# A change to a kernel

A Trainium2 kernel in raw Bass. Each change is traced through the code before it is run; then its result is given, and at the end why.

## The inputs

From the reference program:

~~~python
kernel_name = 'mk_adj_preln_d4_adj_256_5be0ea'
~~~

The reference program's inputs, by name, type and shape:

~~~text
x: float32 [4096, 256]
adj: int32 [4096, 4096]
L0_gnn_W: float32 [256, 256]
L0_gnn_a: float32 [4, 128]
L1_gnn_W: float32 [256, 256]
L1_gnn_a: float32 [512, 1]
L2_gnn_weights: float32 [4, 256, 64]
L2_gnn_biases: float32 [4, 64]
L2_gnn_phis: float32 [4, 128, 1]
L3_gnn_Wq: float32 [256, 256]
L3_gnn_bq: float32 [256]
L3_gnn_Wk: float32 [256, 256]
L3_gnn_bk: float32 [256]
L3_gnn_Wv: float32 [256, 256]
L3_gnn_bv: float32 [256]
~~~

## The kernel

This version passes the check below. Parts that the changes do not touch are left out, as marked.

~~~python
import concourse.bass as bass
from concourse import mybir
from contextlib import ExitStack
F32 = mybir.dt.float32
BF16 = mybir.dt.bfloat16
FP8 = mybir.dt.float8e4
I32 = mybir.dt.int32
I16 = mybir.dt.int16
ALU = mybir.AluOpType
ACT = mybir.ActivationFunctionType
AX = mybir.AxisListType.X
P = 128
N = 4096
D = 256
T = N // P
SLOTS = 24
EPS = 1e-5
GW = D + 8
REACH = 4900.0
DEEP = 5
PAST = 1e30
KS = (23, 14, 13, 12, 12, 11, 11, 10, 10, 10, 9, 9, 9, 9, 8, 8, 8, 8, 8, 7, 7, 7, 7, 6, 6, 6, 6, 5, 5, 5, 4, 3)
DOWN = tuple(range(T))
MIXED = (5, 6, 7, 8, 31, 28, 0, 11, 17, 29, 24, 10, 4, 9, 26, 18, 1, 3, 16, 14, 21, 13, 30, 2, 20, 12, 19, 27, 15, 25, 22, 23)
PAY = 2 * D + 8 + SLOTS
FLOATS = 30100
SPARED = 3
LAST = 14
AHEAD = 28
LATE = 4
SOON = 1 + P * (T - LATE)
EARLY = ((), (6,) * 4, (6,) * 4, (5,) * 4)
class Layer:
    def __init__(self, n, heads, slope, big, order):
        self.n, self.heads, self.slope, self.big, self.order = n, heads, slope, big, order
        self.hd = D // heads
        self.row = (D + 5, D + 2 + SLOTS // 2, D + 8, 2 * D)[n]
        self.slot = max(self.row, D + 8) if n < 3 else self.row
        self.at, self.after = [], []
LAYERS = [Layer(0, 4, 0.2, 1e30, DOWN), Layer(1, 1, 0.01, 9e15, DOWN), Layer(2, 4, 0.2, 1e9, DOWN),
          Layer(3, 4, None, None, MIXED)]
def lay_ring():
    spans, at = [], 0
    for L in LAYERS:
        for t in L.order:
            size = (KS[t] + 1) * L.slot + (D if L.n == 3 else 0)
            at = 0 if at + size > FLOATS else at
            past = [g + 1 for g, (a, b) in enumerate(spans) if a < at + size and b > at]
            L.after.append(max(past + [len(spans) - 7, 0]))
            L.at.append(at)
            spans.append((at, at + size))
            at += size
lay_ring()
def wide(ap, axis, n):
    a = ap.unsqueeze(axis)
    shape = list(a.shape)
    shape[axis] = n
    return a.to_broadcast(shape)
class Steps:
    def __init__(self, sem):
        self.sem, self.n = sem, 0
    def up(self):
        self.n += 1
        return self.n
def weight_loads(L, io, wx, bx, ab):
    out = []
    if L.n == 3:
        for j, w in enumerate("qkv"):
            out.append((wx[:, :, D * j:D * j + D], io["W" + w].rearrange("(k p) n -> p k n", p=P)))
            out.append((bx[0:1, D * j:D * j + D], io["b" + w].unsqueeze(0)))
        return out
    if L.n == 2:
        for k in range(2):
            out.append((wx[:, k, 0:D].rearrange("p (h f) -> p h f", h=4),
                        io["weights"][:, P * k:P * k + P, :].rearrange("h p f -> p h f")))
        out.append((bx[0:1, 0:D], io["biases"].rearrange("h f -> (h f)").unsqueeze(0)))
    else:
        out.append((wx[:, :, 0:D], io[f"W{L.n}"].rearrange("(k p) n -> p k n", p=P)))
    for s in range(2):
        if L.n == 0:
            v = io["a0"][:, 64 * s:64 * s + 64]
        elif L.n == 1:
            v = io["a1"][D * s:D * s + D, :].rearrange("n o -> o n")
        else:
            v = io["phis"][:, 64 * s:64 * s + 64, :].rearrange("h d o -> h (d o)")
        out.append((ab[:, s, :].rearrange("p (h d) -> p h d", h=L.heads), v.partition_broadcast(P)))
    return out
LOADS = (3, 3, 5, 6)
class Dense:
    def __init__(self, nc, ctx, own, io):
        self.io = io
        sem = lambda n: ctx.enter_context(nc.semaphore("g_" + n))
        self.load, self.store, self.made = sem("load"), sem("store"), sem("made")
        self.w_load, self.v_load = sem("w_load"), sem("v_load")
        self.vec, self.act, self.mat = sem("vec"), sem("act"), sem("mat")
        sb = lambda n, s, d=F32: own.enter_context(nc.sbuf_tensor("d_" + n, s, d))
        dr = lambda n, s: nc.dram_tensor("d_" + n, s, F32).ap()
        self.c16 = sb("c", [P, N])
        self.a16 = sb("a", [P, N])
        self.mk = sb("mk", [P, N])
        self.adj = sb("adj", [P, N], I32)
        self.srow = sb("srow", [P, N])
        self.cols = sb("cols", [P, N])
        self.v = sb("v", [P, T, D])
        self.kt = sb("kt", [P, 2, N])
        self.ident = sb("ident", [P, P])
        self.one = sb("one", [1, P])
        self.rowid = sb("rowid", [P, 1])
        self.rows_ = sb("rows", [P, T])
        self.wx = sb("wx", [P, 2, 3 * D])
        self.bx = sb("bx", [1, 3 * D])
        self.ab = sb("ab", [P, 2, D])
        self.x = sb("x", [P, D])
        self.h = sb("h", [P, D])
        self.hT = sb("hT", [P, 2, P])
        self.pr = sb("pr", [P, 3 * D])
        self.qT = sb("qT", [P, 2, P])
        self.y = sb("y", [P, D])
        self.st = sb("st", [P, 16])
        self.s = sb("s", [P, 4])
        self.xd = [io["x"]] + [dr(f"x{n}", [N, D]) for n in range(1, 4)] + [io["out"]]
        self.vd, self.hd = dr("vd", [N, D]), dr("hd", [N, D])
        self.sid, self.sjd = dr("sid", [N, 4]), dr("sjd", [4, N])
        self.qd, self.kd = dr("qd", [P, 2, N]), dr("kd", [P, 2, N])
        self.rd = dr("rd", [P, T])
    def parts(self, L):
        cols = 3 * D if L.n == 3 else D + 2 * L.heads
        return [(0, min(cols, 512), 1)] + ([(512, cols, 2)] if cols > 512 else [])
    def weight_steps(self, L):
        return 0 if L.n == 3 else (8 if L.n == 2 else 4)
    def project_steps(self, L):
        v = 6 + 1 + len(self.parts(L)) + (2 if L.n == 3 else 0)
        p = 1 + len(self.parts(L)) + (2 if L.n == 3 else 0)
        return v, p, {0: 3, 1: 4, 2: 3, 3: 3}[L.n]
    def mask_steps(self, L):
        return 9 if L.n == 3 else (3 if L.n == 2 else 2)
    def head_steps(self, L):
        return (8 if L.n == 3 else 3) + 2 + 8 + 2, (8 if L.n == 3 else 0) + 8 + 1
    def head_loads(self, L):
        return 0 if L.n == 3 else 1
    def attend_steps(self, L):
        v, p = self.head_steps(L)
        return (self.mask_steps(L) + 4 * v * (L.heads // 4) + (v if L.heads == 1 else 0) + self.end_steps(L),
                (8 if L.n == 3 else 0) + L.heads * p, L.heads + (1 if L.n == 0 else 0),
                1 + (1 if L.n in (2, 3) else 0) + (1 if L.n < 3 else 0) + L.heads * self.head_loads(L) + 1
                + (1 if L.n == 1 else 0))
    def end_steps(self, L):
        return {0: 3, 1: 2, 2: 1, 3: 1}[L.n]
    def gpsimd(self, e):
        e.memset(self.ident[:], 0.0).then_inc(self.made)
        e.wait_ge(self.made, 1)
        e.affine_select(out=self.ident[:], in_=self.ident[:], compare_op=ALU.not_equal, fill=1.0, base=0,
                        pattern=[[-1, P]], channel_multiplier=1).then_inc(self.made)
        e.memset(self.one[:], 1.0).then_inc(self.made)
        e.iota(self.rows_[:], [[P, T]], base=0, channel_multiplier=1,
               allow_small_or_imprecise_dtypes=True).then_inc(self.made)
        e.iota(self.cols[:], [[1, N]], base=0, channel_multiplier=0,
               allow_small_or_imprecise_dtypes=True).then_inc(self.made)
    def scalar(self, e):
# ... lines 160 to 165 left out
        for L in LAYERS:
# ... lines 167 to 170 left out
            with e.Fori(0, T) as i:
# ... lines 172 to 180 left out
                else:
                    H = L.heads
# ... lines 183 to 347 left out
    def tensor(self, e):
# ... lines 349 to 352 left out
        for L in LAYERS:
# ... lines 354 to 357 left out
            with e.Fori(0, T) as i:
# ... lines 359 to 363 left out
                for a, b, k in self.parts(L):
                    for c in range(2):
                        m = e.matmul(ps[k][:, 0:b - a], self.hT[:, c, :], self.wx[:, c, a:b], start=(c == 0),
                                     stop=(c == 1 and L.n < 2))
                    if L.n >= 2:
                        m = e.matmul(ps[k][:, 0:b - a], self.one[0:1, :], self.bx[0:1, a:b], start=False, stop=True)
# ... lines 370 to 416 left out
class Sparse:
    def __init__(self, nc, ctx, io, ps):
        self.io, self.ps = io, ps
        sem = lambda n: ctx.enter_context(nc.semaphore("s_" + n))
# ... lines 421 to 447 left out
        dr = lambda n, s, d=F32: nc.dram_tensor("s_" + n, s, d).ap()
# ... lines 449 to 452 left out
        def sb(n, s, d=F32, c=ctx):
            return c.enter_context(nc.sbuf_tensor("s_" + n, s, d))
# ... lines 455 to 492 left out
    def bank(self, b, a=0, n=512):
        return self.ps[:, 512 * b + a:512 * b + a + n]
    def rows(self, L, n):
        t = L.order[n]
        return self.ring[:, L.at[n]:L.at[n] + (KS[t] + 1) * L.slot].rearrange("p (k w) -> p k w", w=L.slot)
    def query(self, n):
        L = LAYERS[3]
        a = L.at[n] + (KS[L.order[n]] + 1) * L.slot
        return self.ring[:, a:a + D]
    def asked_for(self, n):
        return self.bank(4 if n % 2 == 0 else 6, 0, D)
    def total_y(self, n):
        return self.bank(2 + n % 2, 0, D)
    def landed(self, L, n):
        every = lambda M, c: sum(KS[M.order[m]] for m in range(c) if m % 8 == n % 8)
        return 16 * (sum(every(M, T) for M in LAYERS[0:L.n]) + every(L, n + 1))
    def own_landed(self, L, n):
        return 16 * ((4 * L.n + n // 8 + 1) if L.n < 3 else 12 + 2 * (n // 8 + 1))
    def units(self, l, n):
        return 16 + T * (l - 1) + n
    def norms(self, l, n):
        return 8 + T * (l - 1) + n
    def stored(self, l, n):
        return 128 * (l - 1) + (16 if l < 3 else 32) * (n // 4 + 1)
    def scores(self, L, n):
        k, H = KS[L.order[n]] + 1, L.heads
        part = lambda a: a[:, 0:k * H].rearrange("p (k h) -> p k h", h=H)
        return part(self.sc[:, n % 2, :]), part(self.bank(n % 2, 0, 96))
    def project_bank(self, n):
        return 7 if n % 2 == 0 else 5
    def sp_dma(self, e, out, src, sem):
        e.dma_start(out, src, allow_slow_non_contiguous=True).then_inc(sem, 16)
    def sp_weights(self, e, L):
        ab = self.tmp[:, 0, :].rearrange("p (s n) -> p s n", s=2)
        for out, src in weight_loads(L, self.io, self.wx, self.bx, ab):
            self.sp_dma(e, out, src, self.w_in)
    def sp_look(self, e):
# ... lines 530 to 533 left out
        for q in range(32):
            if q % 4 == 2 and q < 30:
                g = q // 4 + 1
                self.sp_dma(e, self.pay[:, 4 * g:4 * g + 4, 0:D], x[:, 4 * g:4 * g + 4, :], self.x_in[g])
# ... lines 538 to 555 left out
    def flag_i(self):
        return self.flag_t[0:1, :]
# ... lines 558 to 573 left out
    def sp_own(self, e, L, n):
# ... lines 575 to 582 left out
        if L.n == 0:
            self.sp_dma(e, g[:, k, 0:D + 8], self.pay_d[rows, D:2 * D + 8], self.own_in[n % 8])
        elif L.n == 3:
            self.sp_dma(e, g[:, k, :], self.tab_d[3][kept, :], self.own_in[n % 8])
            self.sp_dma(e, self.query(n), self.q_d[rows, :], self.own_in[n % 8])
# ... lines 588 to 627 left out
        e.wait_ge(self.made, 9)
        e.affine_select(out=incl[:, P:2 * P], in_=incl[:, 0:P], compare_op=ALU.is_gt, fill=-1.0, base=0,
                        pattern=[[1, P]], channel_multiplier=-1).then_inc(self.made)
        e.memset(self.past[:], 0.0).then_inc(self.made)
        e.wait_ge(self.made, 11)
        e.memset(self.past[0:1, D:D + 4], -PAST).then_inc(self.made)
        e.memset(self.past[0:1, D + 4:D + 5], 0.0).then_inc(self.made)
        e.iota(self.small[:, 0, :], [[P, T]], base=1, channel_multiplier=1,
               allow_small_or_imprecise_dtypes=True).then_inc(self.ruled)
        e.iota(self.ramp[:], [[-1, SLOTS], [0, T]], base=SLOTS, channel_multiplier=0,
               allow_small_or_imprecise_dtypes=True).then_inc(self.ruled)
        e.memset(self.eps[:], EPS).then_inc(self.ruled)
        for room in sorted(set(KS)):
            degrees = [d for d in range(1, SLOTS) if sum(k >= d for k in KS) == sum(k >= room for k in KS)]
            a, b = SLOTS - 1 - degrees[-1], SLOTS - degrees[0]
            e.memset(self.most[:, a:b], float(P * sum(k >= room for k in KS))).then_inc(self.ruled)
    def gp_send(self, e):
        e.wait_ge(self.ranked, 2)
        for t in range(T):
            if t % 4 == 0:
                e.wait_ge(self.picked, t // 4 + 1)
                e.wait_ge(self.tabbed, t + 4)
            e.indirect_dma_start(self.pay_d, bass.IndirectOffsetOnAxis(ap=self.rank_i[:, t:t + 1], axis=0),
                                 self.pay[:, t, :], None).then_inc(self.sent, 16)
    def gp_gather(self, e, L, n, a, b):
        t = L.order[n]
        g = self.rows(L, n)
        early = b < KS[t]
        if L.n == 0:
            e.wait_ge(self.listed, t // 8 + 1)
        if a == 0 and L.after[n]:
            e.wait_ge(self.agg, L.after[n])
        table = self.tab_d[L.n][0:SOON, :] if early else self.tab_d[L.n]
        for k in range(a, b):
            e.indirect_dma_start(g[:, k, 0:L.row], None, table,
                                 bass.IndirectOffsetOnAxis(ap=self.idx[:, t, k:k + 1], axis=0)).then_inc(self.gat[n % 8], 16)
    def gp_home(self, e, n):
        t = LAYERS[3].order[n]
        e.wait_ge(self.x_new, 3 * T + n + 1)
        e.indirect_dma_start(self.io["out"], bass.IndirectOffsetOnAxis(ap=self.home[:, t:t + 1], axis=0),
                             self.xs[:, t, :], None).then_inc(self.out, 16)
    def gp_layer(self, e, L):
        soon = len(EARLY[L.n])
        if L.n == 0:
            e.wait_ge(self.tab0_out, 16 * 5)
            e.wait_ge(self.rank_out, 16)
            e.wait_ge(self.past_out, 16 * 4)
        else:
            for j in range(4):
                e.wait_ge(self.tab_out[j], self.stored(L.n, T - LATE - 4 + j))
            if L.n == 1:
                e.wait_ge(self.lists_out, 16)
            for n in range(soon):
                if L.n == 1:
                    e.wait_ge(self.sorted, n + 1)
                self.gp_gather(e, L, n, 0, EARLY[L.n][n])
            for j in range(4):
                e.wait_ge(self.tab_out[j], self.stored(L.n, T - 4 + j))
            if L.n == 1:
                e.wait_ge(self.sorted, T)
        for n in range(T):
            self.gp_gather(e, L, n, EARLY[L.n][n] if n < soon else 0, KS[L.order[n]])
            if L.n == 3 and n >= 7:
                self.gp_home(e, n - 7)
        if L.n == 3:
            for n in range(T - 7, T):
                self.gp_home(e, n)
            e.wait_ge(self.out, 16 * T)
    def act_look(self, e):
        e.wait_ge(self.made, 3)
        e.activation(self.onesb[:], self.ones[:], ACT.Copy).then_inc(self.copied)
        e.wait_ge(self.shifted_w, 1)
        e.activation(self.bits[:, 0:8], self.bits_i[:].bitcast(F32), ACT.Copy).then_inc(self.copied)
        e.activation(self.bits[:, 8:9], self.ones[:, 0:1], ACT.Copy).then_inc(self.copied)
        e.wait_ge(self.made, 8)
        e.activation(self.wrow[:], self.wrow_f[:].rearrange("p r w -> p (r w)"), ACT.Copy).then_inc(self.copied)
        e.wait_ge(self.made, 10)
        e.activation(self.below[:], self.incl[:].rearrange("p d t -> p (d t)")[:, P:2 * P], ACT.Copy).then_inc(self.copied)
        for q in range(32):
            s, r, m = q // 4, q % 4, q // 2
            e.wait_ge(self.adj_in[r], 16 * (s + 1))
            if q >= 2:
                e.wait_ge(self.piled, q - 1)
            e.activation(self.a8[:, q % 2], self.adj[:, r], ACT.Copy, saturate=False).then_inc(self.conv)
            if r == 0:
                if s:
                    self.act_keys(e, s - 1)
                e.wait_ge(self.var_ok, s + 1)
                e.activation(self.st4[:, 36:40], self.st4[:, 32:36], ACT.Sqrt).then_inc(self.rooted)
                if m:
                    self.act_turned2(e, m - 1)
            elif r == 2:
                if m < LAST:
                    self.act_turned2(e, m - 1)
            else:
                if m and m - 1 < LAST:
                    self.act_rows2(e, m - 1)
                if m < LAST:
                    self.act_hidden2(e, m)
            if q == 19:
                w = self.wx[:, :, GW:GW + 2 * D]
                e.wait_ge(self.gw_in, 64)
                e.activation(w, w, ACT.Square).then_inc(self.squared)
                e.wait_ge(self.normsq, 1)
                e.activation(w[0:1, 0, :], self.bank(5)[0:1, :], ACT.Sqrt, scale=256.0).then_inc(self.rooted_w)
        self.act_keys(e, 7)
        for t in range(0, 2 * LAST, 7):
            self.act_table0(e, t, t + 7)
        for m in range(LAST, T // 2):
            self.act_hidden2(e, m)
            self.act_turned2(e, m)
            self.act_rows2(e, m)
        self.act_table0(e, 2 * LAST, T)
    def act_keys(self, e, s):
        words = self.ps[:, 0:2048].rearrange("p (j n) -> p j n", j=4)[:, :, 0:9 * T].rearrange("p j (r w) -> p j r w", w=9)
        e.wait_ge(self.piled, 4 * s + 4)
        if s >= 2:
            e.wait_ge(self.worded, s - 1)
        e.activation(self.piles[:, s % 2], words[:, :, :, 8], ACT.Copy).then_inc(self.keyed)
        e.activation(self.keys[:, s % 2].rearrange("p j (r w) -> p j r w", w=8), words[:, :, :, 0:8],
                     ACT.Copy).then_inc(self.keyed)
    def act_hidden2(self, e, m):
        st = self.st4
        e.wait_ge(self.normed, m // 2 + 1)
        e.wait_ge(self.turned, m)
        for j in range(2):
            t = 2 * m + j
            e.activation(self.hb[:, j, :], self.pay[:, t, 0:D], ACT.Relu, bias=st[:, 44 + t % 4:45 + t % 4],
                         scale=st[:, 40 + t % 4:41 + t % 4]).then_inc(self.hidden)
    def act_turned2(self, e, m):
        e.wait_ge(self.turned, m + 1)
        e.wait_ge(self.projected, 2 * m)
        e.activation(self.hT[:].rearrange("p j k m -> p (j k m)"), self.bank(6), ACT.Copy).then_inc(self.hT_ok)
    def act_rows2(self, e, m):
        for t in (2 * m, 2 * m + 1):
            e.wait_ge(self.projected, t + 1)
            e.activation(self.pay[:, t, D:2 * D + 8], self.bank(7, 0, D + 8), ACT.Copy).then_inc(self.tabbed)
    def act_table0(self, e, a, b):
        e.wait_ge(self.tabbed, b)
        e.dma_start(self.tab_d[0][0:N, :].rearrange("(t p) d -> p t d", p=P)[:, a:b, 0:D + 4],
                    self.pay[:, a:b, D:2 * D + 4], allow_slow_non_contiguous=True).then_inc(self.tab0_out, 16)
    def act_scale(self, e, l, n):
        st, a = self.stat[:, 16 * (n % 2):16 * (n % 2) + 16], self.as_
        e.wait_ge(self.var_ok, self.norms(l, n) + 1)
        e.activation(st[:, 8:9], st[:, 7:8], ACT.Ln, bias=self.eps[:]).then_inc(self.a)
        e.wait_ge(self.a, a.up())
        e.activation(st[:, 10:11], st[:, 8:9], ACT.Exp, scale=-0.5).then_inc(self.a)
        e.wait_ge(self.a, a.up())
        e.activation(st[:, 11:12], st[:, 12:13], ACT.Copy, scale=st[:, 10:11]).then_inc(self.a)
        e.wait_ge(self.a, a.up())
    def act_hidden(self, e, l, n):
        st = self.stat[:, 16 * (n % 2):16 * (n % 2) + 16]
        self.act_scale(e, l, n)
        if l == 1:
            if n >= 4:
                e.wait_ge(self.tab_out[n % 4], self.stored(1, n - 4))
            h = self.tb[:, n % 4, 0:D]
        else:
            e.wait_ge(self.turned, self.units(l, n) - 1)
            h = self.hb[:, n % 2, :]
        e.activation(h, self.xs[:, n, :], ACT.Relu, bias=st[:, 11:12], scale=st[:, 10:11]).then_inc(self.hidden)
    def act_turned(self, e, l, n):
        j = n % 2
        e.wait_ge(self.turned, self.units(l, n) + 1)
        e.wait_ge(self.projected, T * l + n - 1)
        if l == 3 and n > 1:
            e.wait_ge(self.q_proj, n - 1)
        e.activation(self.hT[:, j].rearrange("p k m -> p (k m)"), self.bank(6, 0, D), ACT.Copy).then_inc(self.hT_ok)
    def act_row(self, e, l, n):
        L = LAYERS[l]
        H = L.heads
        tb, o = self.tb[:, n % 4, :], self.bank(self.project_bank(n))
        rows, kept = slice(P * n, P * n + P), slice(P * n + 1, P * n + P + 1)
        e.wait_ge(self.projected, T * l + n + 1)
        if l > 1:
            e.wait_ge(self.tab_out[n % 4], self.stored(l, n - 4) if n >= 4 else self.stored(l - 1, 28 + n))
        if l == 1:
            e.activation(tb[:, D:D + 2], o[:, D:D + 2], ACT.Copy).then_inc(self.tabbed)
        elif l == 2:
            e.activation(tb[:, 0:D + 2 * H], o[:, 0:D + 2 * H], ACT.Copy).then_inc(self.tabbed)
        else:
            e.wait_ge(self.q_proj, n + 1)
            e.activation(tb[:, 2 * D:3 * D], self.bank(4, 0, D), ACT.Copy, scale=-0.125)
            e.activation(tb[:, 0:2 * D], o, ACT.Copy).then_inc(self.tabbed)
        e.wait_ge(self.tabbed, T * l + n + 1)
        if l < 3:
            e.dma_start(self.tab_d[l][kept, 0:D + 2 * H], tb[:, 0:D + 2 * H],
                        allow_slow_non_contiguous=True).then_inc(self.tab_out[n % 4], 16)
        else:
            e.dma_start(self.tab_d[3][kept, :], tb[:, 0:2 * D],
                        allow_slow_non_contiguous=True).then_inc(self.tab_out[n % 4], 16)
            e.dma_start(self.q_d[rows, :], tb[:, 2 * D:3 * D],
                        allow_slow_non_contiguous=True).then_inc(self.tab_out[n % 4], 16)
    def act_exp(self, e, L, n):
        s, p = self.scores(L, n)
        j = n % 2
        e.wait_ge(self.scored, T * L.n + n + 1)
        for h in range(L.heads):
            m = e.activation(p[:, :, h], s[:, :, h], ACT.Exp, bias=self.least[:, j, h:h + 1], scale=-1.0,
                             accum_out=self.total[:, j, h:h + 1])
        m.then_inc(self.p_ok)
    def act_below(self, e, n):
        em = self.em[:, n % 2, :]
        e.wait_ge(self.agg, n + 1)
        e.activation(em, self.total_y(n), ACT.Relu, scale=-1.0).then_inc(self.ex_in)
        e.wait_ge(self.ex_in, n + 1)
        e.activation(em, em, ACT.Exp, scale=-1.0).then_inc(self.ex_out)
    def act_asked(self, e, n):
        L = LAYERS[3]
        e.wait_ge(self.own_in[n % 8], self.own_landed(L, n))
        if n > 1:
            e.wait_ge(self.scored, 3 * T + n - 1)
        e.activation(self.asked_for(n), self.query(n), ACT.Copy).then_inc(self.asked)
    def act_spare(self, e, n):
        L = LAYERS[3]
        g, p = self.rows(L, n), self.few[:, n % 2]
        e.wait_ge(self.spare_ok, n + 1)
        for k in range(SPARED):
            for h in range(4):
                v = g[:, k, D + 64 * h:D + 64 * h + 64]
                m = e.activation(v, v, ACT.Copy, scale=p[:, k, h:h + 1])
        m.then_inc(self.spared)
    def act_layer(self, e, L):
        l = L.n + 1
        e.preload_act_table_set("natural_log_exp_and_others")
        if l == 1:
            e.wait_ge(self.ruled, 3 + len(set(KS)))
        if l == 4:
            self.act_asked(e, 0)
            self.act_asked(e, 1)
        for n in range(T):
            if l > 1 or n == 0 or n >= AHEAD:
                self.act_exp(e, L, n)
            if l == 1 and n + 1 < AHEAD:
                self.act_exp(e, L, n + 1)
            if l == 4:
                if n + 2 < T:
                    self.act_asked(e, n + 2)
                if n:
                    self.act_spare(e, n - 1)
                continue
            if n and l == 1:
                self.act_below(e, n - 1)
            if n > 1:
                self.act_row(e, l, n - 2)
            if n:
                self.act_hidden(e, l, n - 1)
                self.act_turned(e, l, n - 1)
        if l == 1:
            self.act_below(e, T - 1)
        if l < 4:
            self.act_hidden(e, l, T - 1)
            self.act_row(e, l, T - 2)
            self.act_turned(e, l, T - 1)
            self.act_row(e, l, T - 1)
        else:
            self.act_spare(e, T - 1)
    def vec_weights(self, e, L):
        wx, bx, tmp, vs, H = self.wx, self.bx, self.tmp, self.vs, L.heads
        e.wait_ge(self.w_in, 16 * sum(LOADS[0:L.n + 1]))
        if L.n == 3:
            b = bx[0:1, 0:3 * D]
            e.tensor_copy(self.bs[0:1, :], b).then_inc(self.v)
            e.wait_ge(self.v, vs.up())
            e.tensor_tensor(b, b, self.bs[0:1, :], ALU.subtract).then_inc(self.v)
            e.wait_ge(self.v, vs.up())
            e.tensor_copy(self.bias_part(1), b).then_inc(self.bs_ok)
            e.wait_ge(self.bs_ok, 1)
            e.tensor_tensor(b, b, self.bias_part(1), ALU.subtract).then_inc(self.v)
            e.wait_ge(self.v, vs.up())
            e.tensor_copy(self.bias_part(2), b).then_inc(self.bs_ok)
            return
        ab = tmp[:, 0, :].rearrange("p (s n) -> p s n", s=2)
        prod = tmp[:, 1, :].rearrange("p (k n) -> p k n", k=2)
        for s in (1, 0):
            dst = D + (H if s == 0 else 0)
            e.tensor_tensor(prod, wx[:, :, 0:D], wide(ab[:, s, :], 1, 2), ALU.mult).then_inc(self.v)
            e.wait_ge(self.v, vs.up())
            e.tensor_reduce(wx[:, :, dst:dst + H], prod.rearrange("p k (h d) -> p k h d", h=H), AX,
                            ALU.add).then_inc(self.v)
            e.wait_ge(self.v, vs.up())
            if L.n == 2:
                e.tensor_tensor(prod[0:1, 0, :], bx[0:1, 0:D], ab[0:1, s, :], ALU.mult).then_inc(self.v)
                e.wait_ge(self.v, vs.up())
                e.tensor_reduce(bx[0:1, dst:dst + H], prod[0:1, 0, :].rearrange("p (h d) -> p h d", h=H), AX,
                                ALU.add).then_inc(self.v)
                e.wait_ge(self.v, vs.up())
        e.nop().then_inc(self.w_ok)
    def bias_part(self, n):
        return self.tmp[0:1, n, 0:384].bitcast(BF16)
    def vec_stats(self, e, l, n):
        vs, st = self.vs, self.stat[:, 16 * (n % 2):16 * (n % 2) + 16]
        e.bn_stats(st[:, 0:6], self.xs[:, n, :]).then_inc(self.v)
        e.wait_ge(self.v, vs.up())
        e.wait_ge(self.hidden, T * l + n - 1)
        e.bn_aggr(st[:, 6:8], st[:, 0:6]).then_inc(self.v)
        e.wait_ge(self.v, vs.up())
        e.tensor_scalar(st[:, 12:13], st[:, 6:7], -1.0, None, ALU.mult).then_inc(self.var_ok)
    def vec_look(self, e):
        e.wait_ge(self.made, 7)
        e.tensor_copy(self.bits_i[:], self.bits_f[:]).then_inc(self.v)
        e.wait_ge(self.v, self.vs.up())
        e.tensor_scalar(self.bits_i[:], self.bits_i[:], 23, None, ALU.logical_shift_left).then_inc(self.shifted_w)
        self.vec_weights(e, LAYERS[0])
        for s in range(9):
            if s < 8:
                self.vec_norm4(e, s)
            if s:
                self.vec_words(e, s - 1)
            if s == 7:
                self.vec_degrees(e, 7)
                self.vec_rank(e)
            if s:
                self.vec_decode(e, s - 1)
                self.vec_pick(e, s - 1)
            if s == 5:
                self.vec_bound(e)
        self.vec_decide(e)
    def vec_norm4(self, e, s):
        st, vs = self.st4, self.vs
        mv = st[:, 24:32].rearrange("p (j s) -> p j s", j=4)
        e.wait_ge(self.x_in[s], 16)
        e.wait_ge(self.hidden, 4 * s)
        for j in range(4):
            e.bn_stats(st[:, 6 * j:6 * j + 6], self.pay[:, 4 * s + j, 0:D]).then_inc(self.v)
            vs.up()
        for j in range(4):
            e.wait_ge(self.v, vs.n - 3)
            e.bn_aggr(mv[:, j, :], st[:, 6 * j:6 * j + 6]).then_inc(self.v)
            vs.up()
        e.wait_ge(self.v, vs.n)
        e.tensor_scalar(st[:, 32:36], mv[:, :, 1], EPS, None, ALU.add).then_inc(self.var_ok)
        e.wait_ge(self.rooted, s + 1)
        e.reciprocal(st[:, 40:44], st[:, 36:40]).then_inc(self.v)
        e.wait_ge(self.v, vs.up())
        e.scalar_tensor_tensor(st[:, 44:48], mv[:, :, 0], -1.0, st[:, 40:44], ALU.mult, ALU.mult).then_inc(self.normed)
    def vec_largest(self, e, to, values):
        vs, at = self.vs, [0] * 4
        for step in range(5):
            for j in range(4):
                if step:
                    e.wait_ge(self.v, at[j])
                a = 4 * step
                if step % 2 == 0:
                    e.max(to[:, j, a:a + 8], values[:, j, :]).then_inc(self.v)
                else:
                    e.match_replace(values[:, j, :], to[:, j, a - 4:a + 4], values[:, j, :], 0.0).then_inc(self.v)
                at[j] = vs.up()
        e.wait_ge(self.v, vs.n)
    def vec_degrees(self, e, s):
        e.wait_ge(self.keyed, 2 * s + 1)
        e.tensor_reduce(self.deg[:, 4 * s:4 * s + 4], self.piles[:, s % 2], AX, ALU.add).then_inc(self.v)
        e.wait_ge(self.v, self.vs.up())
    def vec_words(self, e, s):
        e.wait_ge(self.keyed, 2 * s + 2)
        self.vec_largest(e, self.w24, self.keys[:, s % 2])
        if s < 7:
            e.tensor_reduce(self.deg[:, 4 * s:4 * s + 4], self.piles[:, s % 2], AX, ALU.add).then_inc(self.worded)
            if s == 6:
                e.wait_ge(self.worded, 7)
    def vec_rank(self, e):
        vs = self.vs
        flat = lambda a: a.rearrange("p d t -> p (d t)")
        incl, hot, ones = self.incl[:], self.hot[:], SLOTS * T
        every, before = self.ps[:, 0:ones], self.ps[:, 1024:1024 + ones]
        e.wait_ge(self.ruled, 3 + len(set(KS)))
        e.tensor_tensor(hot, self.ramp[:], wide(self.deg[:], 1, SLOTS), ALU.is_equal).then_inc(self.hot_ok)
        e.wait_ge(self.placed, 1)
        e.tensor_tensor_scan(flat(incl), every, flat(hot), 0.0, ALU.add, ALU.max).then_inc(self.v)
        e.wait_ge(self.v, vs.up())
        e.tensor_tensor(self.fits[:], incl[:, 0:SLOTS - 1, T - 1], self.most[:], ALU.is_le).then_inc(self.v)
        e.wait_ge(self.v, vs.up())
        e.tensor_tensor(flat(incl), flat(incl), before, ALU.add).then_inc(self.v)
        e.wait_ge(self.v, vs.up())
        e.tensor_tensor(incl, incl, hot, ALU.mult).then_inc(self.v)
        e.wait_ge(self.v, vs.up())
        e.tensor_reduce(self.rank_f[:], incl.rearrange("p d t -> p t d"), AX, ALU.add).then_inc(self.ranked)
        e.wait_ge(self.ranked, 1)
        e.tensor_copy(self.rank_i[:], self.rank_f[:]).then_inc(self.ranked)
        e.wait_ge(self.ranked, 2)
        e.tensor_scalar(self.rank_f[:], self.rank_f[:], -1.0, float(N), ALU.mult, ALU.add).then_inc(self.ranked)
    def vec_decode(self, e, s):
        vs = self.vs
        K = self.w24[:].rearrange("p j n -> p (j n)")
        wi, wf, base, rest = self.wi[:], self.wf[:], self.base[:], self.rest[:]
        rest3 = rest.rearrange("p (j n) -> p j n", j=4)
        top, exp = self.top, self.exp
        all_ = lambda x: x.rearrange("p j i n -> p (j i n)")
        e.tensor_copy(wi, K).then_inc(self.v)
        e.wait_ge(self.v, vs.up())
        e.tensor_scalar(wi, wi, 255, None, ALU.bitwise_and).then_inc(self.v)
        e.wait_ge(self.v, vs.up())
        e.tensor_copy(wf, wi).then_inc(self.v)
        e.wait_ge(self.v, vs.up())
        e.tensor_scalar(base, wf, 16.0, -134.0, ALU.mult, ALU.add).then_inc(self.v)
        vs.up()
        e.tensor_tensor(rest, K, wf, ALU.subtract).then_inc(self.v)
        e.wait_ge(self.v, vs.up())
        for i in range(DEEP):
            e.tensor_scalar(top[:, :, i, :].bitcast(I32), rest3.bitcast(I32), 0x7F800000, None,
                            ALU.bitwise_and).then_inc(self.v)
            e.wait_ge(self.v, vs.up())
            if i < DEEP - 1:
                e.tensor_tensor(rest3, rest3, top[:, :, i, :], ALU.subtract).then_inc(self.v)
                e.wait_ge(self.v, vs.up())
        e.tensor_scalar(all_(exp[:]), all_(top[:]).bitcast(I32), 23, None, ALU.logical_shift_right).then_inc(self.v)
        e.wait_ge(self.v, vs.up())
        e.tensor_tensor(top[:], exp[:], wide(base.rearrange("p (j n) -> p j n", j=4), 2, DEEP), ALU.add).then_inc(self.v)
        e.wait_ge(self.v, vs.up())
        e.scalar_tensor_tensor(self.cand[:].rearrange("p j c -> p (j c)"), all_(exp[:]), 0.0, all_(top[:]), ALU.is_gt,
                               ALU.mult).then_inc(self.v)
        e.wait_ge(self.v, vs.up())
    def vec_pick(self, e, s):
        vs, sm, of = self.vs, self.small, slice(4 * s, 4 * s + 4)
        lst, flat, to = self.lst[:], self.flat[:], self.pay[:, of, 2 * D + 8:PAY]
        own = sm[:, 0, of]
        self.vec_largest(e, lst, self.cand)
        e.tensor_scalar(flat, lst, 0.0, None, ALU.is_gt).then_inc(self.v)
        e.wait_ge(self.v, vs.up())
        e.tensor_reduce(sm[:, 1, of], flat, AX, ALU.add).then_inc(self.v)
        e.wait_ge(self.v, vs.up())
        e.wait_ge(self.ruled, 1)
        e.tensor_tensor(flat, lst, wide(own, 2, SLOTS), ALU.is_equal).then_inc(self.v)
        e.wait_ge(self.v, vs.up())
        e.tensor_reduce(sm[:, 2, of], flat, AX, ALU.add).then_inc(self.v)
        vs.up()
        e.tensor_copy(to[:, :, SLOTS - 1:SLOTS], own.unsqueeze(2)).then_inc(self.v)
        e.wait_ge(self.v, vs.up())
        e.tensor_tensor(flat, lst, wide(own, 2, SLOTS), ALU.is_gt).then_inc(self.v)
        e.wait_ge(self.v, vs.up())
        e.tensor_tensor(flat, flat, lst, ALU.mult).then_inc(self.v)
        e.wait_ge(self.v, vs.up())
        e.tensor_tensor(to[:, :, 0:SLOTS - 1], flat[:, :, 0:SLOTS - 1], lst[:, :, 1:SLOTS], ALU.max).then_inc(self.picked)
    def vec_bound(self, e):
        vs, w, b = self.vs, self.wx[:, :, GW:GW + 2 * D], self.bx[0:1, GW:GW + 2 * D]
        g = self.stat[0:1, 56:60]
        e.wait_ge(self.rooted_w, 1)
        e.scalar_tensor_tensor(b, b, -1.0, b, ALU.mult, ALU.max).then_inc(self.v)
        e.wait_ge(self.v, vs.up())
        e.tensor_tensor(b, b, w[0:1, 0, :], ALU.add).then_inc(self.v)
        e.wait_ge(self.v, vs.up())
        e.tensor_tensor(b[:, 0:D], b[:, 0:D], b[:, D:2 * D], ALU.mult).then_inc(self.v)
        e.wait_ge(self.v, vs.up())
        e.tensor_reduce(g, b[:, 0:D].rearrange("p (h d) -> p h d", h=4), AX, ALU.add).then_inc(self.v)
        e.wait_ge(self.v, vs.up())
        e.reduce_max(self.stat[0:1, 60:61], g, AX).then_inc(self.v)
        e.wait_ge(self.v, vs.up())
        e.tensor_scalar(self.stat[0:1, 61:62], self.stat[0:1, 60:61], 8.0 * REACH, None, ALU.is_le).then_inc(self.v)
        vs.up()
# ... lines 1077 to 1109 left out
    def vec_scores(self, e, L, n):
        vs, H, k, j = self.vs, L.heads, KS[L.order[n]], n % 2
        s, g = self.scores(L, n)[0], self.rows(L, n)
        mine = g[:, k, D + H:D + 2 * H]
        e.wait_ge(self.own_in[n % 8], self.own_landed(L, n))
        e.wait_ge(self.gat[n % 8], self.landed(L, n))
        e.scalar_tensor_tensor(s, g[:, :, D:D + H], -1.0, wide(mine, 1, k + 1), ALU.mult, ALU.subtract).then_inc(self.v)
        e.wait_ge(self.v, vs.up())
        e.scalar_tensor_tensor(s, s, L.slope, s, ALU.mult, ALU.min).then_inc(self.v)
        e.wait_ge(self.v, vs.up())
        e.tensor_reduce(self.least[:, j, 0:H], s.rearrange("p k h -> p h k"), AX, ALU.min).then_inc(self.scored)
# ... lines 1121 to 1135 left out
    def normals(self, L, n):
        return T * {0: 0, 2: 1, 3: 2}[L.n] + n + 1
    def vec_normal(self, e, L, n):
        vs, H, k, j = self.vs, L.heads, KS[L.order[n]], n % 2
        p, total = self.scores(L, n)[1], self.total[:, j, 0:H]
        e.wait_ge(self.p_ok, T * L.n + n + 1)
        e.reciprocal(total, total).then_inc(self.v)
        e.wait_ge(self.v, vs.up())
        if L.n == 3:
            a = SPARED
            e.tensor_tensor(self.few[:, j], p[:, 0:a], wide(total, 1, a), ALU.mult).then_inc(self.spare_ok)
            e.tensor_tensor(p[:, a:], p[:, a:], wide(total, 1, k + 1 - a), ALU.mult).then_inc(self.normal)
        elif L.n != 1:
            e.tensor_tensor(p, p, wide(total, 1, k + 1), ALU.mult).then_inc(self.normal)
    def vec_places(self, e, n):
# ... lines 1151 to 1174 left out
    def soonest(self, t):
        return max([EARLY[L.n][L.order.index(t)] for L in LAYERS[1:] if L.order.index(t) < len(EARLY[L.n])] + [0])
    def vec_mutual(self, e, n):
        vs = self.vs
        k = KS[n]
        theirs = self.rows(LAYERS[1], n)[:, 0:k, D + 2:D + 2 + SLOTS // 2].bitcast(I16)
        met = self.met[:, 0:k, :]
        e.tensor_scalar(met, theirs, self.vals[:, n, SLOTS - 1:SLOTS], None, ALU.is_equal).then_inc(self.v)
        e.wait_ge(self.v, vs.up())
        e.tensor_reduce(self.hits[:, n, 0:k], met, AX, ALU.add).then_inc(self.v)
        vs.up()
    def sym_i(self):
        return self.missed[0:1, 1:2].bitcast(I32)
# ... lines 1188 to 1204 left out
    def pieces(self, L, n):
        a, b = SPARED if L.n == 3 else 0, KS[L.order[n]] + 1
        c = (a + b + 1) // 2
        return [(a, c), (c, b)] if c < b else [(a, b)]
    def vec_weigh(self, e, L, n):
        H, v0 = L.heads, D if L.n == 3 else 0
        p, parts = self.scores(L, n)[1], self.pieces(L, n)
        if L.n == 1:
            e.wait_ge(self.p_ok, T + n + 1)
        else:
            e.wait_ge(self.normal, self.normals(L, n))
        for a, b in parts:
            g = self.rows(L, n)[:, a:b, v0:v0 + D].rearrange("p k (h d) -> p k h d", h=H)
            e.tensor_tensor(g, g, wide(p[:, a:b], 3, L.hd), ALU.mult).then_inc(self.weighed, 2 // len(parts))
    def vec_finish(self, e, L, n):
        vs, t = self.vs, L.order[n]
        x, y = self.xs[:, t, :], self.total_y(n)
        e.wait_ge(self.agg, T * L.n + n + 1)
        if L.n == 0:
            e.wait_ge(self.xs_in[t // 4], 16)
            e.wait_ge(self.ex_out, n + 1)
            e.scalar_tensor_tensor(x, y, 0.0, x, ALU.max, ALU.add).then_inc(self.v)
            e.wait_ge(self.v, vs.up())
            e.scalar_tensor_tensor(x, self.em[:, n % 2, :], -1.0, x, ALU.add, ALU.add).then_inc(self.x_new)
        elif L.n == 1:
            e.scalar_tensor_tensor(x, y, self.total[:, n % 2, 0:1], x, ALU.mult, ALU.add).then_inc(self.x_new)
        else:
            e.tensor_tensor(x, x, y, ALU.add).then_inc(self.x_new)
        e.wait_ge(self.x_new, T * L.n + n + 1)
    def vec_apart(self, e, n):
        x = self.xs[:, n, :]
        e.wait_ge(self.tabbed, T + n + 1)
        e.tensor_tensor(x, x, self.bank(self.project_bank(n), 0, D), ALU.add).then_inc(self.hw_ok)
    def vec_layer(self, e, L):
        l = L.n + 1
        if L.n == 0:
            self.vec_lists(e)
        if L.n == 1:
            e.wait_ge(self.hw_ok, T)
        if L.n == 2:
            self.vec_symmetric(e)
        if L.n == 3:
            self.vec_last(e, L)
            return
        self.vec_weights(e, LAYERS[l])
        for n in range(T):
            if L.n or n == 0 or n >= AHEAD:
                self.vec_scores(e, L, n)
            if L.n == 0 and (n == 0 or n >= AHEAD):
                self.vec_places(e, n)
            if L.n == 0 and n + 1 < AHEAD:
                self.vec_scores(e, L, n + 1)
                self.vec_places(e, n + 1)
            if L.n == 1:
                self.vec_mutual(e, n)
            if n and (L.n or n >= AHEAD):
                self.vec_finish(e, L, n - 1)
                self.vec_stats(e, l, n - 1)
            self.vec_normal(e, L, n)
            self.vec_weigh(e, L, n)
            if n and L.n == 0 and n < AHEAD:
                self.vec_finish(e, L, n - 1)
                self.vec_stats(e, l, n - 1)
            if L.n == 0 and n > 1:
                self.vec_apart(e, n - 2)
        self.vec_finish(e, L, T - 1)
        self.vec_stats(e, l, T - 1)
        if L.n == 0:
            self.vec_apart(e, T - 2)
            self.vec_apart(e, T - 1)
    def vec_last(self, e, L):
        for n in range(T):
            self.vec_dots(e, n)
            if n:
                self.vec_normal(e, L, n - 1)
                self.vec_weigh(e, L, n - 1)
            if n > 1:
                self.vec_finish(e, L, n - 2)
        self.vec_normal(e, L, T - 1)
        self.vec_weigh(e, L, T - 1)
        self.vec_finish(e, L, T - 2)
        self.vec_finish(e, L, T - 1)
    def pe_look(self, e):
        e.wait_ge(self.copied, 5)
        for q in range(32):
            s, r, m = q // 4, q % 4, q // 2
            e.wait_ge(self.conv, q + 1)
            if r == 0:
                e.wait_ge(self.keyed, 2 * s)
                for j in range(4):
                    e.matmul(self.bank(j, 0, 9 * T), self.onesb[0:1, :], self.wrow[:], start=True, stop=False)
            for b in range(8):
                for j in range(4):
                    a = 9 * (8 * r + b)
                    x = e.matmul(self.bank(j, a, 9), self.a8[:, q % 2, b, P * j:P * j + P], self.bits[:], start=False,
                                 stop=(8 * r + b == T - 1))
            x.then_inc(self.piled)
            if r % 2 and m < LAST:
                self.pe_hidden2(e, m)
            elif r % 2 == 0 and m and m - 1 < LAST:
                self.pe_project2(e, m - 1)
            if q == 19:
                w = self.wx[:, :, GW:GW + 2 * D]
                e.wait_ge(self.squared, 1)
                for c in range(2):
                    x = e.matmul(self.bank(5)[0:1, :], self.ones[:, 0:1], w[:, c, :], start=(c == 0), stop=(c == 1))
                x.then_inc(self.normsq)
        hot = self.hot[:].rearrange("p d t -> p (d t)")
        e.wait_ge(self.keyed, 16)
        e.wait_ge(self.hot_ok, 1)
        for a, b in ((0, 512), (512, SLOTS * T)):
            e.matmul(self.ps[:, a:b], self.onesb[:], hot[:, a:b], start=True, stop=True)
        for a, b in ((0, 512), (512, SLOTS * T)):
            x = e.matmul(self.ps[:, 1024 + a:1024 + b], self.below[:], hot[:, a:b], start=True, stop=True)
        x.then_inc(self.placed)
        for m in range(LAST, T // 2):
            self.pe_hidden2(e, m)
            self.pe_project2(e, m)
        e.wait_ge(self.voted, 1)
        e.matmul(self.bank(4, 0, 1)[0:1, :], self.stat[:, 63:64], self.ones[:, 0:1], start=True,
                 stop=True).then_inc(self.votes)
    def pe_hidden2(self, e, m):
        e.wait_ge(self.hidden, 2 * m + 2)
        e.wait_ge(self.hT_ok, m)
        for j in range(2):
            for k in range(2):
                x = e.transpose(self.bank(6, D * j + P * k, P), self.hb[:, j, P * k:P * k + P], self.ident[:])
        x.then_inc(self.turned)
    def pe_project2(self, e, m):
        cols = D + 8
        e.wait_ge(self.hT_ok, m + 1)
        e.wait_ge(self.w_ok, 1)
        for t in (2 * m, 2 * m + 1):
            e.wait_ge(self.tabbed, t)
            for k in range(2):
                x = e.matmul(self.bank(7, 0, cols), self.hT[:, t % 2, k, :], self.wx[:, k, 0:cols], start=(k == 0),
                             stop=(k == 1))
            x.then_inc(self.projected)
    def pe_hidden(self, e, l, n):
        j = n % 2
        h = self.tb[:, n % 4, 0:D] if l == 1 else self.hb[:, j, :]
        e.wait_ge(self.hidden, T * l + n + 1)
        e.wait_ge(self.hT_ok, self.units(l, n))
        for k in range(2):
            x = e.transpose(self.bank(6, P * k, P), h[:, P * k:P * k + P], self.ident[:])
        x.then_inc(self.turned)
    def pe_project(self, e, l, n):
        j, cols = n % 2, D + 2 * LAYERS[l].heads
        o = self.bank(self.project_bank(n))
        if n == 0:
            if l == 3:
                e.wait_ge(self.bs_in, 32)
            else:
                e.wait_ge(self.w_ok, l + 1)
        e.wait_ge(self.hT_ok, self.units(l, n) + 1)
        e.wait_ge(self.tabbed, max(T, T * l + n - 1))
        if l == 1 and n > 1:
            e.wait_ge(self.hw_ok, n - 1)
        if l == 2 and n == 0:
            e.wait_ge(self.hw_ok, T)
        if l == 3:
            for k in range(2):
                e.matmul(o, self.hT[:, j, k, :], self.wx[:, k, D:3 * D], start=(k == 0), stop=False)
            e.matmul(o, self.onesb[0:3, :], self.bs[:, D:3 * D], start=False, stop=True).then_inc(self.projected)
            q = self.bank(4, 0, D)
            e.wait_ge(self.tabbed, T * l + n)
            for k in range(2):
                e.matmul(q, self.hT[:, j, k, :], self.wx[:, k, 0:D], start=(k == 0), stop=False)
            e.matmul(q, self.onesb[0:3, :], self.bs[:, 0:D], start=False, stop=True).then_inc(self.q_proj)
            return
        for k in range(2):
            x = e.matmul(o[:, 0:cols], self.hT[:, j, k, :], self.wx[:, k, 0:cols], start=(k == 0), stop=(k == 1 and l == 1))
        if l == 2:
            x = e.matmul(o[:, 0:cols], self.ones[0:1, :], self.bx[0:1, 0:cols], start=False, stop=True)
        x.then_inc(self.projected)
    def pe_sum(self, e, L, n):
        g, y, g0 = self.rows(L, n), self.total_y(n), T * L.n + n
        v0, b = D if L.n == 3 else 0, KS[L.order[n]] + 1
        parts = self.pieces(L, n)
        if g0 > 1:
            e.wait_ge(self.x_new, g0 - 1)
        for i, (a, c) in enumerate(parts):
            e.wait_ge(self.weighed, 2 * g0 + (i + 1) * (2 // len(parts)))
            for k in range(a, c):
                x = e.matmul(y, self.ident[:], g[:, k, v0:v0 + D], start=(k == parts[0][0]), stop=(k == b - 1 and L.n < 3))
            if i == 0 and n and L.n in (1, 2):
                self.pe_hidden(e, L.n + 1, n - 1)
        if L.n == 3:
            e.wait_ge(self.spared, n + 1)
            for k in range(SPARED):
                x = e.matmul(y, self.ident[:], g[:, k, v0:v0 + D], start=False, stop=(k == SPARED - 1))
        x.then_inc(self.agg)
    def pe_layer(self, e, L):
        l = L.n + 1
        if L.n == 2:
            e.wait_ge(self.missed_ok, 1)
            e.matmul(self.bank(4, 0, 1)[0:1, :], self.missed[:, 0:1], self.ones[:, 0:1], start=True,
                     stop=True).then_inc(self.met_sum)
            e.wait_ge(self.sym_ok, 1)
        for n in range(T):
            self.pe_sum(e, L, n)
            if n and l == 1:
                self.pe_hidden(e, l, n - 1)
            if n and l < 4:
                self.pe_project(e, l, n - 1)
        if l < 4:
            self.pe_hidden(e, l, T - 1)
            self.pe_project(e, l, T - 1)
def program(nc, x, adj, W0, a0, W1, a1, weights, biases, phis, Wq, bq, Wk, bk, Wv, bv, out):
    io = dict(x=x, adj=adj, W0=W0, a0=a0, W1=W1, a1=a1, weights=weights, biases=biases, phis=phis,
              Wq=Wq, bq=bq, Wk=Wk, bk=bk, Wv=Wv, bv=bv, out=out)
    with ExitStack() as ctx:
        ps = ctx.enter_context(nc.psum_tensor("ps", [P, 4096], F32))
# ... lines 1418 to 1420 left out
        halt = ctx.enter_context(nc.semaphore("halt"))
# ... lines 1422 to 1424 left out
        def chosen(e, sem, flag):
            e.wait_ge(sem, 16)
            return e.value_load(flag, min_val=0, max_val=1)
        @block.sync
        def _(e):
            s.sp_look(e)
            with e.If(chosen(e, s.flag, s.flag_d)):
                for L in LAYERS[0:3]:
                    s.sp_layer(e, L)
                with e.If(chosen(e, s.sym, s.sym_d)):
                    s.sp_layer(e, L3)
# ... lines 1436 to 1508 left out
_INS = ["x", "adj", "L0_gnn_W", "L0_gnn_a", "L1_gnn_W", "L1_gnn_a", "L2_gnn_weights", "L2_gnn_biases", "L2_gnn_phis",
        "L3_gnn_Wq", "L3_gnn_bq", "L3_gnn_Wk", "L3_gnn_bk", "L3_gnn_Wv", "L3_gnn_bv"]
def kernel(**inputs):
# ... lines 1512 to 1517 left out
    for name in _INS:
        a = _np.ascontiguousarray(inputs[name])
        arrays[f"in_{name}_dram"] = a
        args.append(nc.dram_tensor(f"in_{name}_dram", a.shape, _mybir.dt.from_np(a.dtype), kind="ExternalInput").ap())
    args.append(nc.dram_tensor("out_0_dram", (4096, 256), _mybir.dt.float32, kind="ExternalOutput").ap())
# ... lines 1523 to 1526 left out
~~~

## The check

Each version is built for the chip and then run in the instruction-level simulator with its race detector on. The run must end, and the outputs must be finite and agree with the reference within bounds. A version can fail by a data race, a semaphore race, a deadlock, NaN or inf, wrong values, a read of memory that it has not written, or a refusal by the build. The simulator fills memory that was never written with NaN and refuses most reads of bytes that still belong to an earlier tile.

## Change 1, to the kernel above

~~~diff
--- before.py
+++ after.py
@@ -25,7 +25,7 @@
 PAY = 2 * D + 8 + SLOTS
 FLOATS = 30100
 SPARED = 3
-LAST = 14
+LAST = 13
 AHEAD = 28
 LATE = 4
 SOON = 1 + P * (T - LATE)
@@ -731,13 +731,13 @@
                 e.wait_ge(self.normsq, 1)
                 e.activation(w[0:1, 0, :], self.bank(5)[0:1, :], ACT.Sqrt, scale=256.0).then_inc(self.rooted_w)
         self.act_keys(e, 7)
-        for t in range(0, 2 * LAST, 7):
-            self.act_table0(e, t, t + 7)
+        for t in range(0, 24, 6):
+            self.act_table0(e, t, t + 6)
         for m in range(LAST, T // 2):
             self.act_hidden2(e, m)
             self.act_turned2(e, m)
             self.act_rows2(e, m)
-        self.act_table0(e, 2 * LAST, T)
+        self.act_table0(e, 24, T)
     def act_keys(self, e, s):
         words = self.ps[:, 0:2048].rearrange("p (j n) -> p j n", j=4)[:, :, 0:9 * T].rearrange("p j (r w) -> p j r w", w=9)
         e.wait_ge(self.piled, 4 * s + 4)
@@ -934,11 +934,12 @@
                 self.vec_norm4(e, s)
             if s:
                 self.vec_words(e, s - 1)
+            if s:
+                self.vec_decode(e, s - 1)
             if s == 7:
                 self.vec_degrees(e, 7)
                 self.vec_rank(e)
             if s:
-                self.vec_decode(e, s - 1)
                 self.vec_pick(e, s - 1)
             if s == 5:
                 self.vec_bound(e)
~~~

### Trace

1. The hunks.
 - `LAST = 14` becomes 13. It is read by `pe_look` and `act_look`, so it touches bank 6, bank 7, `hT`, `hb`, `pay` and the semaphores `hidden`, `turned`, `hT_ok`, `projected`, `tabbed`.
 - In the tail of `act_look`, the table stores become four of 6 tiles (0 to 24) and one of 24 to 32, on `tab0_out`.
 - In `vec_look`, `vec_decode(s - 1)` moves ahead of `vec_degrees`/`vec_rank` at s == 7. It touches `w24`, `wi`, `rest`, `top`, `exp`, `cand` and the counter `v`.

2. Table stores: how many increments does `tab0_out` get? `range(0, 24, 6)` gives 0, 6, 12, 18, so four stores, and the last call makes five. `gp_layer` waits for `16 * 5`, which is 80, so the count agrees. Each store waits `tabbed` >= b (6, 12, 18, 24, 32). The first four wait for at most 24, and `act_rows2(11)` brings `tabbed` to 24 in the loop. The tiles 0 to 31 are all covered once. This hunk closes.

3. PE calls with LAST = 13. `if r % 2 and m < LAST` runs `pe_hidden2(m)` at odd q = 1, 3, ..., 25, for m = 0 to 12. `elif r % 2 == 0 and m and m - 1 < LAST` runs `pe_project2(m - 1)` at q = 2, 4, ..., 26, for 0 to 12. The tail does 13, 14, 15. Each m occurs once on this engine.

4. ACT calls for `hidden2` and `rows2`. For odd r, `act_hidden2(m)` runs for m = 0 to 12 and `act_rows2(m - 1)` for 0 to 12, the latter at q = 3 up to q = 27. The tail does 13 to 15. These match PE.

5. ACT calls for `turned2`: do they match too? There are two places. At r == 0, `if m: self.act_turned2(e, m - 1)` has no bound on LAST; q = 4, 8, ..., 28 gives m - 1 = 1, 3, ..., 13. At r == 2, `if m < LAST` with q = 2, 6, ..., 22 gives m - 1 = 0, 2, ..., 10. At q = 26, m is 13 and `13 < 13` is false, so `act_turned2(12)` is not issued. Under the old constant, 13 < 14 held, which issued 12 at q = 26, and 13 at q = 28 was inside LAST. Now 12 is missing and 13 is called at q = 28 and again in the tail.

6. Counts up to the gap.
 - First trip: `act_turned2(0)` at q = 2 waits `turned` >= 1, which `pe_hidden2(0)` at q = 1 gives; `hT_ok` becomes 1, and `pe_project2(0)` waits for 1.
 - Middle trip: `act_turned2(11)` at q = 24 makes `hT_ok` 12; `pe_project2(11)` waits for 12 and brings `projected` to 24.
 - At q = 25, ACT does `act_rows2(11)`, which waits `projected` >= 24, then `act_hidden2(12)`; PE does `pe_hidden2(12)`, and `turned` becomes 13.
 - At q = 26, ACT only converts, and `hT_ok` stays 12.

7. PE at q = 26: `pe_project2(12)` runs `e.wait_ge(self.hT_ok, m + 1)`, which needs 13. ACT at q = 27 waits `piled` >= 26, which PE's q = 26 matmuls give before that project, converts, then enters `act_rows2(12)`: `e.wait_ge(self.projected, t + 1)` with t = 24 needs 25. `projected` is 24, and 25 comes only from `pe_project2(12)`. ACT's next increment of `hT_ok` lies at q = 28, behind this wait. So PE waits for ACT and ACT waits for PE.

8. Could another increment free either? The printed increments of `hT_ok` are in `act_turned2` and `act_turned`, both ACT, and `act_turned` belongs to the later layers. The offset `return 16 + T * (l - 1) + n` counts sixteen from this phase, all from ACT. `projected` comes from PE projections only. Even past q = 27, `act_turned2(13)` at q = 28 would want `turned` >= 14, which PE makes only in its tail. No release is found.

9. Is the point certainly reached? `act_hidden2(12)` needs `normed` >= 7, from `vec_norm4(6)`, which waits `hidden` >= 24, reached at m = 11. `vec_bound` at s == 5 waits `rooted_w`, made at q == 19. Both are met.

10. Decode order. `vec_words(6)` fills `w24` and waits on its `vec_largest` steps before decode reads it, so the read is ordered in either position. Whether decode's buffers share bytes with `hot` or `incl` is in left-out lines. At s == 7 Vector needs `keyed` >= 14 from `act_keys(6)` at q = 28, behind the stuck ACT, so this order is not met.

11. Weighing: the store counts close and the decode move comes after the stall. The missing `act_turned2(12)` stops PE and ACT against each other on every schedule, before any output is written. The forecast is a deadlock.

Verdict before the run: it deadlocks (chance of passing: 2 in 100).

### Result

The version deadlocked.

~~~text
DeadlockException: Deadlock detected!
simulate(): machine quiescent with 19 timeline(s) still parked — deadlock:
  core 0 I-133: parked on SemWait { wait: SyncWait { sync_type: semaphore, id: 141, ant_name: Some("s_ranked"), wait_mode: sem_ge_imm, wait_value: Some(3), wait_reg: None }, receive_overhead_ns: 0 }
  core 0 I-16997: parked on SemWait { wait: SyncWait { sync_type: semaphore, id: 170, ant_name: Some("s_hT"), wait_mode: sem_ge_imm, wait_value: Some(13), wait_reg: None }, receive_overhead_ns: 12 }
  core 0 I-4677: parked on SemWait { wait: SyncWait { sync_type: semaphore, id: 171, ant_name: Some("s_proj"), wait_mode: sem_ge_imm, wait_value: Some(25), wait_reg: None }, receive_overhead_ns: 8 }
  core 0 I-621: parked on SemWait { wait: SyncWait { sync_type: semaphore, id: 141, ant_name: Some("s_ranked"), wait_mode: sem_ge_imm, wait_value: Some(2), wait_reg: None }, receive_overhead_ns: 8 }
  core 0 I-9380: parked on SemWait { wait: SyncWait { sync_type: semaphore, id: 168, ant_name: Some("s_hidden"), wait_mode: sem_ge_imm, wait_value: Some(28), wait_reg: None }, receive_overhead_ns: 7 }
[cut]
~~~

## Trying a fix

Steps 5 to 8 found this: `s_hT` waiting for 13 is `pe_project2(12)`, `s_proj` waiting for 25 is `act_rows2(12)`. Step 9 missed `s_hidden` 28, the wait of `vec_norm4(7)`: ACT's q = 28 needs its `var_ok` before the tail's `act_hidden2(13)`. Both ACT schedules need mending.

~~~diff
--- before.py
+++ after.py
@@ -715,13 +715,13 @@
                 e.wait_ge(self.var_ok, s + 1)
                 e.activation(self.st4[:, 36:40], self.st4[:, 32:36], ACT.Sqrt).then_inc(self.rooted)
-                if m:
+                if m and m - 1 < LAST:
                     self.act_turned2(e, m - 1)
             elif r == 2:
-                if m < LAST:
+                if m - 1 < LAST:
                     self.act_turned2(e, m - 1)
             else:
                 if m and m - 1 < LAST:
                     self.act_rows2(e, m - 1)
-                if m < LAST:
+                if m <= LAST:
                     self.act_hidden2(e, m)
             if q == 19:
@@ -735,5 +735,6 @@
             self.act_table0(e, t, t + 6)
         for m in range(LAST, T // 2):
-            self.act_hidden2(e, m)
+            if m > LAST:
+                self.act_hidden2(e, m)
             self.act_turned2(e, m)
             self.act_rows2(e, m)
~~~

ACT now issues each `act_turned2` once, 12 at q = 26 and 13 in the tail. `act_hidden2(13)` runs at q = 27 behind `turned` 13 and brings `hidden` to 28, so `vec_norm4(7)` proceeds and cannot overwrite statistics still needed. The tail then starts `act_hidden2` at 14, and the totals stay 32 and 16. The remaining risk is the moved decode: if `cand` shares bytes with `hot` or `incl`, which left-out lines decide, `vec_rank` spoils it. Chance of passing: 72 in 100.

The patched version passed the check.

The run confirms that both rings are gone and that the outputs agree; the patched version was not run on a chip. The patch cures the fault and keeps `LAST = 13`, the new table stores and the moved decode. What it gives up is that `act_hidden2(13)` stays in the loop, so `LAST` bounds that call one pair later than the others. No hunk was tested alone. The doubt about `cand` was a guess at left-out lines.

## Why change 1 failed

The deciding rule comes from the code: a wait whose only remaining increments lie behind it, in a ring of queues, cannot be met. The first ring joins PE and ACT, the second ACT and Vector. `LAST = 14` protected these lines: 13 < 14 held at q = 26 and at q = 27, so both calls came inside the loop. A chip would hang too; the Trainium skill's page "Debugging Trainium Hangs" lists unsatisfiable semaphore waits as a cause.

The trace in hindsight. The forecast was right, by the right cause. Step 5 decided it by finding the missing `act_turned2(12)`, and steps 6 and 7 gave the counts. Step 7 has one false detail, which changes nothing: `piled` rises once per q, so 26 is reached by PE's q = 25 matmuls, not by those of q = 26. The trace also misses the second ring that `LAST = 13` makes through `vec_norm4(7)`, so restoring `act_turned2(12)` alone would not have been enough.

Step 10 names `keyed` >= 14, which is a true need, but Vector reaches `vec_norm4(7)` first and parks there. Step 10's doubt whether decode's buffers share bytes with `hot` or `incl` rested on left-out lines; the patched version keeps the moved decode, and the check found no race and no wrong value in that order.

To carry over. When a constant that bounds a software-pipelined phase changes, list by index every call on each engine around the cutoff, because branches split by q % 4 with unequal bounds may work only for one value of the constant. Do the same for every other engine whose waits count those calls.
